# A change to a kernel

A Trainium2 kernel in raw Bass. Each change is traced through the code before it is run; then its result is given, and at the end why.

## The inputs

From the reference program:

~~~python
kernel_name = 'mk_decoder_postln_d1_seqx_r8_1fe567'
~~~

The reference program's inputs, by name, type and shape:

~~~text
x: float32 [32, 128, 128]
ctx_1024: float32 [32, 128, 128]
fside_BxS2_0: float32 [32, 128]
L0_attn_ln0_w: float32 [128]
L0_attn_ln0_b: float32 [128]
L0_attn_ln1_w: float32 [4, 128]
L0_attn_ln1_b: float32 [4, 128]
L0_attn_ln2_w: float32 [4, 128]
L0_attn_ln2_b: float32 [4, 128]
L0_attn_time_decay: float32 [4, 128]
L0_attn_time_first: float32 [4, 128]
L0_attn_tmk: float32 [4, 128]
L0_attn_tmv: float32 [4, 128]
L0_attn_tmr: float32 [4, 128]
L0_attn_Wk: float32 [4, 128, 128]
L0_attn_Wv: float32 [4, 128, 128]
L0_attn_Wr: float32 [4, 128, 128]
L0_attn_Wo: float32 [4, 128, 128]
L0_attn_cmk: float32 [4, 128]
L0_attn_cmr: float32 [4, 128]
L0_attn_Wck: float32 [4, 512, 128]
L0_attn_Wcv: float32 [4, 128, 512]
L0_attn_Wcr: float32 [4, 128, 128]
L0_xattn_Wq: float32 [128, 128]
L0_xattn_Wk: float32 [128, 128]
L0_xattn_Wv: float32 [128, 128]
L0_xattn_Wo: float32 [128, 128]
L0_ffn_router_W: float32 [2, 128, 6]
L0_ffn_router_b: float32 [2, 6]
L0_ffn_gate_bias: float32 [2, 6]
L0_ffn_exp_Wup: float32 [6, 128, 128]
L0_ffn_exp_bup: float32 [6, 128]
L0_ffn_exp_Wg: float32 [6, 128, 128]
L0_ffn_exp_bg: float32 [6, 128]
L0_ffn_exp_Wdown: float32 [6, 128, 128]
L0_ffn_exp_bdown: float32 [6, 128]
L0_ffn_share_Wup: float32 [128, 256]
L0_ffn_share_bup: float32 [256]
L0_ffn_share_Wg: float32 [128, 128]
L0_ffn_share_bg: float32 [128]
L0_ffn_share_Wdown: float32 [128, 128]
L0_ffn_share_bdown: float32 [128]
L0_ffn_norm_w: float32 [2, 128]
~~~

## The kernel

This version passes the check below. Parts that the changes do not touch are left out, as marked.

~~~python
from contextlib import ExitStack
import concourse.bass as bass
from concourse import mybir
P = 128
LAYERS = 4
ROWS = 4
N = ROWS * P
PAD = P + 1
STREAMS = 2
HEADS = 16
HEAD = P // HEADS
GROUPS = HEADS // 4
DIAG = 4 * 64 + HEAD
EXPERTS = 6
SHARED = 2
ROUNDS = 2
FF = 4
EPS = 1e-5
RMS_EPS = 1e-6
FAR = -1e38
TOP = 40.0
F32 = mybir.dt.float32
F32R = mybir.dt.float32r
ALU = mybir.AluOpType
ACT = mybir.ActivationFunctionType
AX = mybir.AxisListType
VEC = {name: 4 * n for n, name in enumerate(
    ["ln1_w", "ln1_b", "ln2_w", "ln2_b", "decay", "first", "tmk", "tmv", "tmr", "cmk", "cmr"])}
VEC_BUP, VEC_SBUP, VEC_BG, VEC_SBG, VEC_N = 44, 50, 52, 58, 59
WR, WK, WV, WO, WCR, WCK, WCV, LAYER_W = 0, 1, 2, 3, 4, 5, 9, 13
UNITS = SHARED + EXPERTS
ROW_LN0W, ROW_LN0B, ROW_NORM, ROW_RB, ROW_GB = 0, P, 2 * P, 4 * P, 4 * P + ROUNDS * EXPERTS
ROW_N = ROW_GB + ROUNDS * EXPERTS
WROWS = 2 * EXPERTS + SHARED
SIGNALS = [
    "x_loaded", "ctx_loaded", "bias_loaded", "stored",
    "var", "rstd", "xn", "xT", "h", "mixed", "r_ready", "k_ready", "v_ready", "sr", "kp", "args",
    "decays", "den", "inv", "act_own", "rwkv", "wo", "mixed2", "kf", "relu", "squared", "cr", "sig", "cv", "x_new",
    "qT", "kT", "vT", "k_kept", "high", "low", "v_kept", "windows", "dup", "dup_out", "dup_out2", "bias_split", "s_ready", "s_max",
    "mT", "mT_out", "st_ready", "probs", "pv", "heads_out", "logs", "inverse", "divided", "attn",
    "gate", "gate_max", "gate_exp", "w_split", "wT", "wT_out", "up", "h_out", "g_ready", "silu", "wb", "t_out",
    "z_part", "z_done",
    "next_var", "next_rstd",
]
def network(nc, xs, ctxT, biasT, bias_rows, wl, wx, we, wrout, vec, rows, bdown, const, dup, out):
    PAIRS = out.shape[0] // (ROWS * STREAMS)
    with ExitStack() as ctx:
        def sb(name, shape, dt=F32):
            return ctx.enter_context(nc.sbuf_tensor(name, shape, dt))
        def per_stream(name, shape, dt=F32):
            return [sb(f"{name}{s}", shape, dt) for s in range(STREAMS)]
        W = sb("W", [P, LAYERS * LAYER_W, P])
        WX = sb("WX", [P, 5, P])
        WE = sb("WE", [P, UNITS * 3, P])
        WROUT = sb("WROUT", [P, ROUNDS * EXPERTS])
        VECS = sb("VECS", [P, VEC_N])
        ROWB = sb("ROWB", [P, ROW_N])
        BDOWN = sb("BDOWN", [WROWS, P])
        CONST = sb("CONST", [P, P + 64])
        IDENT = CONST[:, 0:P]
        LOWER = CONST[:, P:P + EXPERTS * EXPERTS]
        PART = CONST[:, P + 36:P + 37]
        NEGEYE = CONST[:, P + 48:P + 48 + GROUPS]
        DUP = sb("DUP", [P, 4 * GROUPS, P], F32R)
        ONES2 = sb("ONES2", [P, P], F32R)
        WSEL = sb("WSEL", [WROWS, EXPERTS], F32R)
        NEGW = sb("NEGW", [P, LAYERS])
        ZTOP = sb("ZTOP", [P, LAYERS])
        WPAD = sb("WPAD", [P, LAYERS, ROWS * PAD])
        HALF = sb("HALF", [P, ROWS])
# ... lines 71 to 87 left out
        cv = per_stream("cv", [P, ROWS, PAD])
        sa = per_stream("sa", [P, ROWS, PAD])
        sbb = per_stream("sbb", [P, ROWS, PAD])
        num = per_stream("num", [P, ROWS, P])
        kf = per_stream("kf", [P, FF, N])
# ... lines 93 to 114 left out
        ps = [ctx.enter_context(nc.psum_tensor(f"ps{s}", [P, 4, N], F32)) for s in range(STREAMS)]
        def inner(t):
            return t[:, :, 1:PAD]
        def before(t):
            return t[:, :, 0:P]
        def windows(s, at):
            v = vz[s][:, :].rearrange("p (t r) -> p t r", r=DIAG)[:, :, 0:4 * 64]
            return v.rearrange("p t (g c) -> p t g c", c=64)[:, :, :, at:at + HEAD]
        def flat(t):
            return t[:, :, :].rearrange("p b t -> p (b t)")
        ee = den = dh
        zz = [inner(t) for t in pp]
        bhi = lo
        wT = [t[0:WROWS, :] for t in hi]
        xa = xn
        xT = mr
        probs = kf
        x1 = [t[:, 2, :].rearrange("p (b t) -> p b t", b=ROWS) for t in kf]
        vals = dh
        brow = [t[:, FF - 1, :] for t in kf]
        mT = [t[:, :].rearrange("p (g t) -> p g t", t=P) for t in hi]
        heads = [[mk[s][:, :], mv[s][:, :]] for s in range(STREAMS)]
        inv = [[sr[s][:, :], num[s][:, :, :].rearrange("p b t -> p (b t)")] for s in range(STREAMS)]
        h_e = [[mk[s][:, :], dh[s][:, :, :].rearrange("p b t -> p (b t)")] for s in range(STREAMS)]
        silu_e = [[mv[s][:, :], num[s][:, :, :].rearrange("p b t -> p (b t)")] for s in range(STREAMS)]
        t_e = [[sr[s][:, :], kf[s][:, 0, :]] for s in range(STREAMS)]
        setup = {n: ctx.enter_context(nc.semaphore("set_" + n)) for n in
                 ("loads", "dup_loads", "pads", "consts", "own", "half", "wx", "we")}
        w_loaded = [ctx.enter_context(nc.semaphore(f"w_loaded{l}")) for l in range(LAYERS)]
        sig = {n: [ctx.enter_context(nc.semaphore(f"{n}{s}")) for s in range(STREAMS)] for n in SIGNALS}
        dve_own = [ctx.enter_context(nc.semaphore(f"dve_own{s}")) for s in range(STREAMS)]
        used = [q for pair in sig.values() for q in pair] + dve_own
        def slots():
            for k in range(2 * LAYERS + 1):
                time_mix = (k % 2, k // 2) if k < 2 * LAYERS else None
                channel_mix = ((k - 1) % 2, (k - 1) // 2) if k else None
                yield time_mix, channel_mix
        def load_x(sp, s, first):
            sp.dma_start(x0[s][:, :, :], xs[bass.ds(first, ROWS), :, :].rearrange("b t c -> t b c")).then_inc(
                sig["x_loaded"][s], 16)
        steps = [0, 0]
        def done(s, ins):
            ins.then_inc(dve_own[s], 1)
            steps[s] += 1
            return steps[s]
        def ahead_stats(dve, s, src):
            for b in range(ROWS):
                n = done(s, nc.vector.bn_stats(next_stats[s][:, b, :], src[s][:, b, :]))
            dve.wait_ge(dve_own[s], n)
            for b in range(ROWS):
                n = done(s, nc.vector.bn_aggr(next_mvar[s][:, b, :], next_stats[s][:, b, :]))
            dve.wait_ge(dve_own[s], n)
            nc.vector.tensor_scalar(next_veps[s][:, :], next_mvar[s][:, :, 1], EPS, None, ALU.add).then_inc(
                sig["next_var"][s], 1)
        def ahead_norm(dve, s):
            dve.wait_ge(sig["next_rstd"][s], 1)
            for b in range(ROWS):
                n = done(s, nc.vector.tensor_scalar(x1[s][:, b, :], x0[s][:, b, :], next_mvar[s][:, b, 0:1],
                                                    next_rstd[s][:, b:b + 1], ALU.subtract, ALU.mult))
            dve.wait_ge(dve_own[s], n)
            row = ROWB[:, ROW_LN0W:ROW_LN0W + P].unsqueeze(1).broadcast_to([P, ROWS, P])
            n = done(s, nc.vector.tensor_tensor(x1[s], x1[s], row, ALU.mult))
            dve.wait_ge(dve_own[s], n)
            row = ROWB[:, ROW_LN0B:ROW_LN0B + P].unsqueeze(1).broadcast_to([P, ROWS, P])
            n = done(s, nc.vector.tensor_tensor(x1[s], x1[s], row, ALU.add))
            dve.wait_ge(dve_own[s], n)
        def ahead_root(pool, s, nth):
            pool.wait_ge(sig["next_var"][s], nth)
            nc.gpsimd.tensor_tensor(next_rstd[s][:, :], next_veps[s][:, :], HALF[:, :], ALU.pow).then_inc(
                sig["next_rstd"][s], 1)
        with nc.Block() as block:
            @block.sync
            def _(sp):
                for s in range(STREAMS):
                    load_x(sp, s, s * ROWS)
                sp.dma_start(VECS[:, :], vec).then_inc(setup["loads"], 16)
                sp.dma_start(ROWB[:, :], rows).then_inc(setup["loads"], 16)
                sp.dma_start(CONST[:, :], const).then_inc(setup["loads"], 16)
                for half in range(2):
                    sp.dma_start(kf[half][:, 0:2, :].rearrange("p a b -> p (a b)"), dup[:, half, :]).then_inc(
                        setup["dup_loads"], 16)
                sp.dma_start(BDOWN[:, :], bdown).then_inc(setup["dup_loads"], 16)
                sp.dma_start(WROUT[:, :], wrout).then_inc(setup["dup_loads"], 16)
            @block.scalar
            def _(act):
                for l in range(LAYERS):
                    if l == 1:
                        act.wait_ge(setup["loads"], 16 * 3)
                    act.dma_start(W[:, LAYER_W * l:LAYER_W * (l + 1), :], wl[:, LAYER_W * l:LAYER_W * (l + 1), :]
                                  ).then_inc(w_loaded[l], 16)
                act.dma_start(WX[:, :, :], wx).then_inc(setup["wx"], 16)
                act.dma_start(WE[:, :, :], we).then_inc(setup["we"], 16)
                nc.scalar.activation(NEGW[:, :], VECS[:, VEC["decay"]:VEC["decay"] + LAYERS], ACT.Exp).then_inc(
                    setup["own"], 1)
            @block.vector
            def _(dve):
                nc.vector.memset(HALF[:, :], -0.5).then_inc(setup["half"], 1)
                for s in range(STREAMS):
                    dve.wait_ge(sig["x_loaded"][s], 16)
                    ahead_stats(dve, s, x0)
                dve.wait_ge(setup["loads"], 16 * 3)
                for s in range(STREAMS):
                    ahead_norm(dve, s)
                    ahead_stats(dve, s, x1)
                nc.vector.tensor_copy(ONES2[:, :], CONST[:, P + 38:P + 39].broadcast_to([P, P]))
                nc.vector.tensor_copy(WSEL[:, :], CONST[0:WROWS, P + 40:P + 40 + EXPERTS])
                nc.vector.tensor_scalar(ZTOP[:, :], VECS[:, VEC["first"]:VEC["first"] + LAYERS], -1.0, TOP,
                                        ALU.mult, ALU.add)
                for s in range(STREAMS):
                    nc.vector.memset(wts[s][:, :, 2 * EXPERTS:WROWS], 1.0)
                dve.wait_ge(setup["own"], 1)
                dve.wait_ge(setup["pads"], 1)
                for l in range(LAYERS):
                    nc.vector.tensor_scalar(WPAD[:, l, :], WPAD[:, l, :], NEGW[:, l:l + 1], None,
                                            ALU.subtract).then_inc(setup["consts"], 1)
                dve.wait_ge(setup["consts"], LAYERS)
                wp = WPAD[:, :, :].rearrange("p l (b t) -> p (l b) t", t=PAD)
                nc.vector.memset(wp[:, :, 0:1], FAR)
                dve.wait_ge(setup["dup_loads"], 16 * 4)
                for half in range(2):
                    nc.vector.tensor_copy(
                        DUP[:, 2 * GROUPS * half:2 * GROUPS * (half + 1), :].rearrange("p a b -> p (a b)"),
                        kf[half][:, 0:2, :].rearrange("p a b -> p (a b)"))
            @block.gpsimd
            def _(pool):
                nc.gpsimd.memset(WPAD[:, :, :], 0.0).then_inc(setup["pads"], 1)
                pool.wait_ge(setup["half"], 1)
                for s in range(STREAMS):
                    ahead_root(pool, s, 1)
                for s in range(STREAMS):
                    nc.gpsimd.memset(hp[s][:, :, 0:1], 0.0)
                    nc.gpsimd.memset(kp[s][:, :, 0:1], FAR)
                    nc.gpsimd.memset(smax[s][:, :, :], 0.0)
                    nc.gpsimd.memset(vz[s][:, :], 0.0).then_inc(setup["pads"], 1)
                    pool.wait_ge(setup["pads"], s + 2)
                    nc.gpsimd.memset(windows(s, 32), 1.0)
                    for t in (aa, cc, cv):
                        nc.gpsimd.memset(t[s][:, :, 0:1], 0.0)
                for s in range(STREAMS):
                    ahead_root(pool, s, 2)
        nc.all_engine_barrier(sems_to_clear=range(used[0].num, used[-1].num + 1))
        with nc.Fori(0, PAIRS) as pair:
            with nc.Block() as block:
                both = range(STREAMS)
                @block.sync
                def _(sp):
                    for s in both:
                        first = pair * (STREAMS * ROWS) + s * ROWS
                        sp.dma_start(ctxs[s][:, :], ctxT[:, bass.ds(first * P, N)]).then_inc(
                            sig["ctx_loaded"][s], 16)
                        sp.dma_start(kbias[s][:, :], biasT[:, bass.ds(first, ROWS)]).then_inc(
                            sig["bias_loaded"][s], 16)
                    for s in both:
                        first = pair * (STREAMS * ROWS) + s * ROWS
                        sp.wait_ge(sig["cv"][s], LAYERS)
                        sp.dma_start(brow[s][:, :], bias_rows[:, bass.ds(first * P, N)]).then_inc(
                            sig["bias_loaded"][s], 16)
                    for s in both:
                        sp.wait_ge(sig["var"][s], 2 * LAYERS)
                        load_x(sp, s, pair * (STREAMS * ROWS) + (STREAMS + s) * ROWS)
                    for s in both:
                        first = pair * (STREAMS * ROWS) + s * ROWS
                        sp.wait_ge(sig["xn"][s], 2 * LAYERS + 4)
                        sp.dma_start(out[bass.ds(first, ROWS), :, :].rearrange("b t c -> t b c"), xn[s][:, :, :]
                                     ).then_inc(sig["stored"][s], 16)
                    for s in both:
                        sp.wait_ge(sig["stored"][s], 16)
                @block.gpsimd
                def _(pool):
                    norms = 2 * LAYERS + 1 + ROUNDS + 1
                    order = []
                    for time_mix, channel_mix in slots():
                        order += [part[0] for part in (time_mix, channel_mix) if part]
                    seen = [0, 0]
                    def root(s):
                        seen[s] += 1
                        pool.wait_ge(sig["var"][s], seen[s])
                        nc.gpsimd.tensor_tensor(rstd[s][:, :], veps[s][:, :], HALF[:, :], ALU.pow).then_inc(
                            sig["rstd"][s], 1)
                    for s in order:
                        root(s)
                    for s in both:
                        for tile in inv[s]:
                            nc.gpsimd.memset(tile, 0.0)
                    for b in range(ROWS):
                        for s in both:
                            pool.wait_ge(sig["v_kept"][s], 1)
                            if b:
                                pool.wait_ge(sig["pv"][s], b)
                            nc.gpsimd.tensor_copy(windows(s, 0), vals[s][:, b, :].rearrange(
                                "p (t g d) -> p t g d", g=4, d=HEAD)).then_inc(
                                sig["windows"][s], 1)
                    for n in range(norms - seen[0]):
                        for s in both:
                            root(s)
                        if n < 2:
                            for s in both:
                                ahead_root(pool, s, n + 1)
                @block.tensor
                def _(pe):
                    def transposes(s, src, bank):
                        for b in range(ROWS):
                            last = nc.tensor.transpose(ps[s][:, bank, b * P:(b + 1) * P], src[s][:, b, :], IDENT)
                        return last
                    def token_major(s, src, w, bank, first=True, stop=True):
                        for b in range(ROWS):
                            last = nc.tensor.matmul(ps[s][:, bank, b * P:(b + 1) * P], src[:, b * P:(b + 1) * P], w,
                                                    start=first and b == 0, stop=stop, skip_group_check=True)
                        return last
                    def product(s, w, src, bank, start=True, stop=True):
                        return nc.tensor.matmul(ps[s][:, bank, :], w, src, start=start, stop=stop)
                    def features(c, m, f):
                        product(c, W[:, LAYER_W * m + WCK + f, :], mk[c][:, :], f).then_inc(sig["kf"][c], 1)
                    def features_out(c, m, f):
                        pe.wait_ge(sig["squared"][c], FF * m + f + 1)
                        return token_major(c, kf[c][:, f, :], W[:, LAYER_W * m + WCV + f, :], 1, f == 0, f == FF - 1)
                    for time_mix, channel_mix in slots():
# ... lines 332 to 369 left out
                    def scores(s, rows_of, cols_of, toks):
                        for t in range(GROUPS):
                            for g in range(4):
                                part = slice(32 * g, 32 * g + 32)
                                last = nc.tensor.matmul(ps[s][:, g, t * P:(t + 1) * P], rows_of[s][part, t, toks],
                                                        cols_of[s][part, t, toks], start=False, stop=t == GROUPS - 1,
                                                        skip_group_check=True)
                        return last
# ... lines 378 to 417 left out
                    def turn_maxima(s, b):
                        pe.wait_ge(sig["s_max"][s], b + 1)
                        nc.tensor.transpose(ps[s][:, 0, 0:P], smax[s][:, :, :].rearrange("p g t -> p (g t)"),
                                            IDENT).then_inc(sig["mT"][s], 1)
                    def scores_by_key(s, b):
                        pe.wait_ge(sig["mT_out"][s], b + 1)
                        for g in range(4):
                            parts = slice(32 * g, 32 * g + GROUPS)
                            nc.tensor.matmul(ps[s][:, g, :], ONES2[parts, :],
                                             mT[s][parts, :, :].rearrange("p t q -> p (t q)"),
                                             start=True, stop=False, skip_group_check=True)
                        scores(s, ks, qs, slice(b * P, (b + 1) * P)).then_inc(sig["st_ready"][s], 1)
                    def weighted(s, b):
                        pe.wait_ge(sig["probs"][s], b + 1)
                        pe.wait_ge(sig["windows"][s], b + 1)
                        for g in range(4):
                            for t in range(GROUPS):
                                at = 64 * (4 * t + g)
                                half = 64 * (g % 2)
                                last = nc.tensor.matmul(
                                    ps[s][half:half + 64, 0, (g // 2) * P:(g // 2 + 1) * P],
                                    vz[s][:, at:at + 64], probs[s][:, g, t * P:(t + 1) * P],
                                    start=g < 2 and t == 0, stop=t == GROUPS - 1, skip_group_check=True)
                        last.then_inc(sig["pv"][s], 1)
# ... lines 442 to 455 left out
                    for j in range(ROUNDS):
# ... lines 457 to 462 left out
                        def up(u):
                            for s in both:
                                if u:
                                    pe.wait_ge(sig["h_out"][s], UNITS * j + u)
                                else:
                                    pe.wait_ge(sig["h"][s], 2 * LAYERS + 2 + j)
                                product(s, WE[:, u, :], xT[s][:, :], 0).then_inc(sig["up"][s], 1)
                        def gate(u):
                            n = UNITS * j + u
                            for s in both:
                                pe.wait_ge(sig["h_out"][s], n + 1)
                                if n:
                                    pe.wait_ge(sig["silu"][s], n)
                                product(s, WE[:, UNITS + u, :], h_e[s][u % 2], 1).then_inc(sig["g_ready"][s], 1)
                        up(0)
                        for s in both:
                            for b in range(ROWS):
                                last = nc.tensor.matmul(ps[s][:, 2, b * EXPERTS:(b + 1) * EXPERTS],
                                                        xT[s][:, b * P:(b + 1) * P],
                                                        WROUT[:, j * EXPERTS:(j + 1) * EXPERTS],
                                                        start=b == 0, stop=True, skip_group_check=True)
                            last.then_inc(sig["gate"][s], 1)
                        gate(0)
                        up(1)
                        for u in range(UNITS):
                            n = UNITS * j + u
                            if u == SHARED:
                                for s in both:
                                    pe.wait_ge(sig["w_split"][s], j + 1)
                                    for b in range(ROWS):
                                        last = nc.tensor.transpose(ps[s][0:WROWS, 2, b * P:(b + 1) * P], wts[s][:, b, :],
                                                                   IDENT)
                                    last.then_inc(sig["wT"][s], 1)
                            if u >= SHARED:
                                for s in both:
                                    if u == SHARED:
                                        pe.wait_ge(sig["wT_out"][s], j + 1)
                                    else:
                                        pe.wait_ge(sig["t_out"][s], n)
                                    product(s, WSEL[:, u - SHARED:u - SHARED + 1].broadcast_to([WROWS, P]), wT[s][:, :],
                                            2).then_inc(sig["wb"][s], 1)
                            if u < UNITS - 1:
                                gate(u + 1)
                            for s in both:
                                pe.wait_ge(sig["t_out"][s], n + 1)
                                token_major(s, t_e[s][u % 2], WE[:, 2 * UNITS + u, :], 3, u == 0, False).then_inc(
                                    sig["z_part"][s], 1)
                            if u < UNITS - 2:
                                up(u + 2)
                        for s in both:
                            for b in range(ROWS):
# ... lines 514 to 518 left out
                def _(act):
                    def vecs(name, l):
                        return VECS[:, VEC[name] + l:VEC[name] + l + 1]
                    def normed_h(s, l, half):
                        act.wait_ge(sig["xT"][s], 2 * l + half)
                        nc.scalar.activation(inner(hp[s]), ps[s][:, 0, :].rearrange("p (b t) -> p b t", t=P),
                                             ACT.Identity, scale=vecs(f"ln{half}_w", l),
                                             bias=vecs(f"ln{half}_b", l)).then_inc(sig["h"][s], 1)
                    def relu(c, m, f):
                        act.wait_ge(sig["kf"][c], FF * m + f + 1)
                        nc.scalar.activation(kf[c][:, f, :], ps[c][:, f, :], ACT.Relu).then_inc(sig["relu"][c], 1)
                    def square(c, m, f):
                        act.wait_ge(sig["relu"][c], FF * m + f + 1)
                        nc.scalar.activation(kf[c][:, f, :], kf[c][:, f, :], ACT.Square).then_inc(
                            sig["squared"][c], 1)
                    for time_mix, channel_mix in slots():
# ... lines 535 to 540 left out
                        if time_mix:
                            act.wait_ge(sig["k_ready"][s], l + 1)
                            nc.scalar.activation(inner(kp[s]), ps[s][:, 1, :].rearrange("p (b t) -> p b t", t=P),
                                                 ACT.Identity).then_inc(sig["kp"][s], 1)
                            act.wait_ge(sig["r_ready"][s], l + 1)
                            nc.scalar.activation(sr[s][:, :], ps[s][:, 3, :], ACT.Sigmoid).then_inc(sig["sr"][s], 1)
# ... lines 547 to 549 left out
                        if time_mix:
                            nc.scalar.preload_act_table_set("natural_log_exp_and_others")
                            act.wait_ge(sig["args"][s], 3 * l + 1)
                            nc.scalar.activation(inner(cc[s]), inner(cc[s]), ACT.Exp).then_inc(sig["decays"][s], 1)
                            act.wait_ge(sig["args"][s], 3 * l + 2)
                            nc.scalar.activation(inner(aa[s]), inner(aa[s]), ACT.Exp, scale=-1.0).then_inc(
# ... lines 556 to 558 left out
                                sig["decays"][s], 1)
                            if channel_mix:
                                relu(c, m, 0)
                                relu(c, m, 1)
                        if channel_mix:
                            relu(c, m, 2)
                            relu(c, m, 3)
                            square(c, m, 0)
                            square(c, m, 1)
                        if time_mix:
                            act.wait_ge(sig["den"][s], l + 1)
                            nc.scalar.activation(den[s][:, :, :], den[s][:, :, :], ACT.Ln).then_inc(
                                sig["act_own"][s], 1)
                            act.wait_ge(sig["act_own"][s], l + 1)
                            nc.scalar.activation(den[s][:, :, :], den[s][:, :, :], ACT.Exp, scale=-1.0).then_inc(
                                sig["inv"][s], 1)
                        if channel_mix:
                            square(c, m, 2)
                            square(c, m, 3)
                            act.wait_ge(sig["cr"][c], m + 1)
                            nc.scalar.activation(sr[c][:, :], ps[c][:, 0, :], ACT.Sigmoid).then_inc(sig["sig"][c], 1)
                    for s in both:
                        act.wait_ge(sig["xT"][s], 2 * LAYERS + 1)
                        nc.scalar.activation(xT[s][:, :], ps[s][:, 0, :], ACT.Identity).then_inc(sig["h"][s], 1)
                    for s in both:
                        act.wait_ge(sig["vT"][s], 1)
                        nc.scalar.activation(vals[s][:, :, :], ps[s][:, 3, :].rearrange("p (b c) -> p b c", b=ROWS),
                                             ACT.Identity).then_inc(sig["v_kept"][s], 1)
                    for which in range(2):
                        for s in both:
# ... lines 589 to 594 left out
                            source = ps[s][:, 1, :] if which == 0 else mv[s][:, :]
                            nc.scalar.activation(hi[s][:, :], source, ACT.Identity).then_inc(sig["high"][s], 1)
                            if which == 0:
                                act.wait_ge(sig["kT"][s], 1)
                                nc.scalar.activation(mv[s][:, :], ps[s][:, 2, :], ACT.Identity).then_inc(
                                    sig["k_kept"][s], 1)
                        for s in both:
                            dst = ks if which else qs
                            for t in range(0, GROUPS, 2):
                                act.wait_ge(sig["dup"][s], GROUPS * which + t + 1)
                                nc.scalar.activation(dst[s][:, t, :], ps[s][:, t, :], ACT.Identity).then_inc(
                                    sig["dup_out"][s], 1)
                    nc.scalar.preload_act_table_set("natural_log_exp_and_others")
                    def exponentials(s, b):
                        act.wait_ge(sig["st_ready"][s], b + 1)
                        act.wait_ge(sig["bias_loaded"][s], 32)
                        if b:
                            act.wait_ge(sig["pv"][s], b)
                        nc.scalar.activation(probs[s][:, :, :].rearrange("p a b -> p (a b)"),
                                             ps[s][:, :, :].rearrange("p a b -> p (a b)"), ACT.Exp,
                                             bias=kbias[s][:, b:b + 1], scale=HEAD ** -0.5).then_inc(
                            sig["probs"][s], 1)
                    def heads_to_sbuf(s, b):
                        act.wait_ge(sig["pv"][s], b + 1)
                        for k in range(2):
                            last = nc.scalar.activation(heads[s][k][:, b * P:(b + 1) * P],
                                                        ps[s][:, 0, k * P:(k + 1) * P], ACT.Identity)
                        last.then_inc(sig["heads_out"][s], 1)
                    def logs(s, b):
                        act.wait_ge(sig["heads_out"][s], b + 1)
                        act.wait_ge(sig["windows"][s], 1)
                        for k in range(2):
                            for q in (0, 64):
                                last = nc.scalar.activation(inv[s][k][q:q + 32, b * P:(b + 1) * P],
                                                            heads[s][k][q + 32:q + 64, b * P:(b + 1) * P], ACT.Ln)
                        last.then_inc(sig["logs"][s], 1)
# ... lines 631 to 637 left out
                    for s in both:
                        act.wait_ge(sig["logs"][s], ROWS)
                        for k in range(2):
                            nc.scalar.activation(inv[s][k], inv[s][k], ACT.Exp, scale=-1.0).then_inc(
                                sig["inverse"][s], 1)
                    for j in range(ROUNDS):
                        for s in both:
                            act.wait_ge(sig["xT"][s], 2 * LAYERS + 2 + j)
                            nc.scalar.activation(xT[s][:, :], ps[s][:, 0, :], ACT.Identity).then_inc(sig["h"][s], 1)
                        def up_out(u):
                            n = UNITS * j + u
                            at = VEC_SBUP + u if u < SHARED else VEC_BUP + u - SHARED
                            for s in both:
                                act.wait_ge(sig["up"][s], n + 1)
                                if n > 1:
                                    act.wait_ge(sig["t_out"][s], n - 1)
                                nc.scalar.activation(h_e[s][u % 2], ps[s][:, 0, :], ACT.Identity,
                                                     bias=VECS[:, at:at + 1]).then_inc(sig["h_out"][s], 1)
                        up_out(0)
                        for u in range(UNITS):
                            n = UNITS * j + u
                            at = VEC_SBG if u < SHARED else VEC_BG + u - SHARED
                            for s in both:
                                act.wait_ge(sig["g_ready"][s], n + 1)
                                nc.scalar.activation(silu_e[s][u % 2], ps[s][:, 1, :], ACT.Silu,
                                                     bias=VECS[:, at:at + 1]).then_inc(sig["silu"][s], 1)
                            if u < UNITS - 1:
                                up_out(u + 1)
                            if u == 0:
                                for s in both:
                                    act.wait_ge(sig["gate_max"][s], j + 1)
                                    nc.scalar.activation(gt[s][:, :, :], gt[s][:, :, :], ACT.Exp).then_inc(
                                        sig["gate_exp"][s], 1)
                            if u == SHARED:
                                for s in both:
                                    act.wait_ge(sig["wT"][s], j + 1)
                                    nc.scalar.activation(wT[s], ps[s][0:WROWS, 2, :], ACT.Identity).then_inc(
                                        sig["wT_out"][s], 1)
                @block.vector
                def _(dve):
                    norms = [0, 0]
                    halves = [0, 0]
                    steps[:] = [0, 0]
                    def need(s, n):
                        dve.wait_ge(dve_own[s], n)
                    def variances(s, src, eps, rms=False):
                        for b in range(ROWS):
                            n = done(s, nc.vector.bn_stats(stats[s][:, b, :], src[s][:, b, :]))
                        need(s, n)
                        for b in range(ROWS):
                            n = done(s, nc.vector.bn_aggr(mvar[s][:, b, :], stats[s][:, b, :]))
                        need(s, n)
                        if rms:
                            n = done(s, nc.vector.tensor_tensor(msq[s][:, :], mvar[s][:, :, 0], mvar[s][:, :, 0],
# ... lines 692 to 698 left out
                    def normed(s, dst, src):
                        norms[s] += 1
                        dve.wait_ge(sig["rstd"][s], norms[s])
                        for b in range(ROWS):
                            last = nc.vector.tensor_scalar(dst[s][:, b, :], src[s][:, b, :], mvar[s][:, b, 0:1],
                                                           rstd[s][:, b:b + 1], ALU.subtract, ALU.mult)
                        return last
                    def vecs(name, l):
                        return VECS[:, VEC[name] + l:VEC[name] + l + 1]
                    def back(s, l, n):
                        dve.wait_ge(sig["h"][s], 2 * l + n)
                        need(s, done(s, nc.vector.tensor_tensor(dh[s][:, :, :], inner(hp[s]), before(hp[s]),
                                                                ALU.subtract)))
                    def mix(s, l, dst, name):
                        return nc.vector.scalar_tensor_tensor(
                            dst[s][:, :].rearrange("p (b t) -> p b t", t=P), dh[s][:, :, :], vecs(name, l),
                            before(hp[s]), ALU.mult, ALU.add)
                    for time_mix, channel_mix in slots():
# ... lines 717 to 738 left out
                        if channel_mix and not time_mix:
                            mix(c, m, mr, "cmr").then_inc(sig["mixed2"][c], 1)
                        if time_mix:
                            dve.wait_ge(sig["kp"][s], l + 1)
# ... lines 743 to 752 left out
                            if channel_mix:
                                mix(c, m, mr, "cmr").then_inc(sig["mixed2"][c], 1)
                            v = ps[s][:, 2, :].rearrange("p (b t) -> p b t", t=P)
                            dve.wait_ge(sig["v_ready"][s], l + 1)
                            dve.wait_ge(sig["decays"][s], 3 * l + 1)
                            n_cv = done(s, nc.vector.tensor_tensor(inner(cv[s]), inner(cc[s]), v, ALU.mult))
                            dve.wait_ge(sig["decays"][s], 3 * l + 2)
                            n_b = done(s, nc.vector.tensor_tensor_scan(flat(sbb[s]), flat(aa[s]), flat(cc[s]), 0.0,
                                                                       ALU.mult, ALU.add))
                            dve.wait_ge(sig["decays"][s], 3 * l + 3)
                            done(s, nc.vector.tensor_tensor(num[s][:, :, :], zz[s], v, ALU.mult))
                            need(s, n_b)
                            nc.vector.tensor_tensor(den[s][:, :, :], zz[s], before(sbb[s]), ALU.add).then_inc(
                                sig["den"][s], 1)
                            need(s, n_cv)
                            n_a = done(s, nc.vector.tensor_tensor_scan(flat(sa[s]), flat(aa[s]), flat(cv[s]), 0.0,
                                                                       ALU.mult, ALU.add))
                            need(s, n_a)
                            need(s, done(s, nc.vector.tensor_tensor(num[s][:, :, :], num[s][:, :, :], before(sa[s]),
                                                                    ALU.add)))
                            dve.wait_ge(sig["sr"][s], l + 1)
                            n_sr = done(s, nc.vector.tensor_tensor(
                                num[s][:, :, :], num[s][:, :, :], sr[s][:, :].rearrange("p (b t) -> p b t", t=P),
                                ALU.mult))
                            dve.wait_ge(sig["inv"][s], l + 1)
                            need(s, n_sr)
                            nc.vector.tensor_tensor(num[s][:, :, :], num[s][:, :, :], den[s][:, :, :],
                                                    ALU.mult).then_inc(sig["rwkv"][s], 1)
                        if time_mix:
                            dve.wait_ge(sig["wo"][s], l + 1)
                            need(s, done(s, nc.vector.tensor_tensor(
                                x[s][:, :, :], x[s][:, :, :] if l else x1[s], ps[s][:, 0, :].rearrange("p (b t) -> p b t", t=P),
                                ALU.add)))
                            variances(s, x, EPS)
                        if channel_mix:
                            dve.wait_ge(sig["sig"][c], m + 1)
                            dve.wait_ge(sig["cv"][c], m + 1)
                            need(c, done(c, nc.vector.tensor_tensor(sr[c][:, :], sr[c][:, :], ps[c][:, 1, :],
                                                                    ALU.mult)))
# ... lines 792 to 799 left out
                    for s in both:
# ... lines 801 to 806 left out
                        nc.vector.tensor_tensor(bsp[s][:, :], brow[s][:, :], bhi[s][:, :].bitcast(F32),
                                                ALU.subtract).then_inc(sig["bias_split"][s], 1)
                    for which in range(2):
                        for s in both:
# ... lines 811 to 824 left out
                    def maxima(s, b):
                        dve.wait_ge(sig["s_ready"][s], b + 1)
                        nc.vector.tensor_reduce(smax[s][:, :, 0:GROUPS],
                                                ps[s][:, :, :].rearrange("p g (t k) -> p g t k", k=P),
                                                AX.X, ALU.max).then_inc(sig["s_max"][s], 1)
                    def maxima_to_blocks(s, b):
                        dve.wait_ge(sig["mT"][s], b + 1)
                        nc.vector.tensor_tensor(mT[s][:, :, :],
                                                ps[s][:, 0, 0:P].unsqueeze(1).broadcast_to([P, GROUPS, P]),
                                                NEGEYE.unsqueeze(2).broadcast_to([P, GROUPS, P]),
                                                ALU.mult).then_inc(sig["mT_out"][s], 1)
# ... lines 836 to 851 left out
                    for j in range(ROUNDS):
# ... lines 853 to 856 left out
                        for s in both:
                            dve.wait_ge(sig["gate"][s], j + 1)
                            need(s, done(s, nc.vector.tensor_tensor(
                                gt[s][:, :, :], ps[s][:, 2, 0:ROWS * EXPERTS].rearrange("p (b e) -> p b e", e=EXPERTS),
# ... lines 861 to 882 left out
                                                                    ALU.add)))
                            need(s, done(s, nc.vector.tensor_reduce(gmax[s][:, :], gt[s][:, :, :], AX.X, ALU.max)))
                            nc.vector.tensor_tensor(gt[s][:, :, :], gt[s][:, :, :],
                                                    gmax[s][:, :].unsqueeze(2).broadcast_to([P, ROWS, EXPERTS]),
                                                    ALU.subtract).then_inc(sig["gate_max"][s], 1)
                        for u in range(UNITS):
                            n = UNITS * j + u
                            for s in both:
                                dve.wait_ge(sig["silu"][s], n + 1)
                                if n > 1:
                                    dve.wait_ge(sig["z_part"][s], n - 1)
                                mul = nc.vector.tensor_tensor(t_e[s][u % 2], silu_e[s][u % 2], h_e[s][u % 2], ALU.mult)
                                if u < SHARED:
                                    mul.then_inc(sig["t_out"][s], 1)
                                else:
                                    halves[s] = done(s, mul)
                            if u == 0:
                                for s in both:
                                    dve.wait_ge(sig["gate_exp"][s], j + 1)
                                    need(s, done(s, nc.vector.tensor_reduce(gmax[s][:, :], gt[s][:, :, :], AX.X, ALU.add)))
                                    need(s, done(s, nc.vector.reciprocal(gmax[s][:, :], gmax[s][:, :])))
                                    need(s, done(s, nc.vector.tensor_tensor(
                                        gt[s][:, :, :], gt[s][:, :, :],
                                        gmax[s][:, :].unsqueeze(2).broadcast_to([P, ROWS, EXPERTS]), ALU.mult)))
                                    need(s, done(s, nc.vector.tensor_copy(whi[s][:, :, :], gt[s][:, :, :])))
                                    n1 = done(s, nc.vector.tensor_copy(wts[s][:, :, 0:EXPERTS], whi[s][:, :, :].bitcast(F32)))
                                    need(s, n1)
                                    nc.vector.tensor_tensor(wts[s][:, :, EXPERTS:2 * EXPERTS], gt[s][:, :, :],
                                                            whi[s][:, :, :].bitcast(F32), ALU.subtract).then_inc(
                                        sig["w_split"][s], 1)
                            if u >= SHARED:
                                for s in both:
                                    need(s, halves[s])
                                    dve.wait_ge(sig["wb"][s], EXPERTS * j + u - SHARED + 1)
                                    nc.vector.tensor_tensor(t_e[s][u % 2], t_e[s][u % 2], ps[s][:, 2, :],
                                                            ALU.mult).then_inc(sig["t_out"][s], 1)
                            if u > SHARED:
                                step, s = divmod(u - SHARED - 1, STREAMS)
                                if (j, step) == (0, 0):
                                    dve.wait_ge(sig["x_loaded"][s], 16)
                                    ahead_stats(dve, s, x0)
                                elif (j, step) == (0, 1):
                                    ahead_norm(dve, s)
                                elif (j, step) == (1, 0):
                                    ahead_stats(dve, s, x1)
                        for s in both:
                            src = x if j else xa
                            dve.wait_ge(sig["z_done"][s], j + 1)
# ... lines 931 to 934 left out
                        for s in both:
                            norms[s] += 1
                            dve.wait_ge(sig["rstd"][s], norms[s])
                            for b in range(ROWS):
                                last = nc.vector.scalar_tensor_tensor(
                                    x[s][:, b, :], x[s][:, b, :], rstd[s][:, b:b + 1],
                                    ROWB[:, ROW_NORM + j * P:ROW_NORM + (j + 1) * P], ALU.mult, ALU.mult)
                            last.then_inc(sig["x_new"][s], 1)
                    for s in both:
                        dve.wait_ge(sig["x_new"][s], ROUNDS)
                        need(s, done(s, nc.vector.tensor_tensor(x[s][:, :, :], x[s][:, :, :], xa[s][:, :, :],
                                                                ALU.add)))
# ... lines 947 to 950 left out
def kernel(**inputs):
# ... lines 952 to 959 left out
    def chunks(w):
        return [w[:, i:i + P] for i in range(0, w.shape[1], P)]
# ... lines 962 to 965 left out
    wo = np.zeros((2, P, P), np.float32)
# ... lines 967 to 970 left out
    wx = [t[n].T for n in ("Wq", "Wk", "Wv")] + list(wo)
    we = chunks(f["share_Wup"]) + list(f["exp_Wup"]) + [f["share_Wg"]] * SHARED + list(f["exp_Wg"])
# ... lines 973 to 1006 left out
    args = [nc.dram_tensor(n, v.shape, mb.dt.from_np(v.dtype), kind="ExternalInput").ap() for n, v in arrays.items()]
    out = nc.dram_tensor("out", a["x"].shape, F32, kind="ExternalOutput").ap()
# ... lines 1009 to 1012 left out
~~~

## The check

Each version is built for the chip and then run in the instruction-level simulator with its race detector on. The run must end, and the outputs must be finite and agree with the reference within bounds. A version can fail by a data race, a semaphore race, a deadlock, NaN or inf, wrong values, a read of memory that it has not written, or a refusal by the build. The simulator fills memory that was never written with NaN and refuses most reads of bytes that still belong to an earlier tile.

## Change 1, to the kernel above

~~~diff
--- before.py
+++ after.py
@@ -35,10 +35,10 @@
 SIGNALS = [
     "x_loaded", "ctx_loaded", "bias_loaded", "stored",
     "var", "rstd", "xn", "xT", "h", "mixed", "r_ready", "k_ready", "v_ready", "sr", "kp", "args",
-    "decays", "den", "inv", "act_own", "rwkv", "wo", "mixed2", "kf", "relu", "squared", "cr", "sig", "cv", "x_new",
+    "decays", "den", "inv", "rwkv", "wo", "mixed2", "kf", "relu", "squared", "cr", "sig", "cv", "x_new",
     "qT", "kT", "vT", "k_kept", "high", "low", "v_kept", "windows", "dup", "dup_out", "dup_out2", "bias_split", "s_ready", "s_max",
     "mT", "mT_out", "st_ready", "probs", "pv", "heads_out", "logs", "inverse", "divided", "attn",
-    "gate", "gate_max", "gate_exp", "w_split", "wT", "wT_out", "up", "h_out", "g_ready", "silu", "wb", "t_out",
+    "gate", "gate_max", "gate_exp", "w_split", "wT", "wT_out", "up", "h_out", "g_ready", "silu", "wb", "wb_kept", "t_half", "t_out",
     "z_part", "z_done",
     "next_var", "next_rstd",
 ]
@@ -137,9 +137,10 @@
         inv = [[sr[s][:, :], num[s][:, :, :].rearrange("p b t -> p (b t)")] for s in range(STREAMS)]
         h_e = [[mk[s][:, :], dh[s][:, :, :].rearrange("p b t -> p (b t)")] for s in range(STREAMS)]
         silu_e = [[mv[s][:, :], num[s][:, :, :].rearrange("p b t -> p (b t)")] for s in range(STREAMS)]
+        wb_e = [[flat(sa[s])[:, 0:N], flat(sbb[s])[:, 0:N]] for s in range(STREAMS)]
         t_e = [[sr[s][:, :], kf[s][:, 0, :]] for s in range(STREAMS)]
         setup = {n: ctx.enter_context(nc.semaphore("set_" + n)) for n in
-                 ("loads", "dup_loads", "pads", "consts", "own", "half", "wx", "we")}
+                 ("loads", "dup_loads", "pads", "own", "half", "wx", "we")}
         w_loaded = [ctx.enter_context(nc.semaphore(f"w_loaded{l}")) for l in range(LAYERS)]
         sig = {n: [ctx.enter_context(nc.semaphore(f"{n}{s}")) for s in range(STREAMS)] for n in SIGNALS}
         dve_own = [ctx.enter_context(nc.semaphore(f"dve_own{s}")) for s in range(STREAMS)]
@@ -226,8 +227,8 @@
                 dve.wait_ge(setup["pads"], 1)
                 for l in range(LAYERS):
                     nc.vector.tensor_scalar(WPAD[:, l, :], WPAD[:, l, :], NEGW[:, l:l + 1], None,
-                                            ALU.subtract).then_inc(setup["consts"], 1)
-                dve.wait_ge(setup["consts"], LAYERS)
+                                            ALU.subtract).then_inc(setup["own"], 1)
+                dve.wait_ge(setup["own"], LAYERS + 1)
                 wp = WPAD[:, :, :].rearrange("p l (b t) -> p (l b) t", t=PAD)
                 nc.vector.memset(wp[:, :, 0:1], FAR)
                 dve.wait_ge(setup["dup_loads"], 16 * 4)
@@ -304,12 +305,28 @@
                             nc.gpsimd.tensor_copy(windows(s, 0), vals[s][:, b, :].rearrange(
                                 "p (t g d) -> p t g d", g=4, d=HEAD)).then_inc(
                                 sig["windows"][s], 1)
-                    for n in range(norms - seen[0]):
+                    def scaled(s, j, u):
+                        nth = EXPERTS * j + u - SHARED + 1
+                        pool.wait_ge(sig["t_half"][s], nth)
+                        pool.wait_ge(sig["wb_kept"][s], nth)
+                        nc.gpsimd.tensor_tensor(t_e[s][u % 2], t_e[s][u % 2], wb_e[s][u % 2], ALU.mult).then_inc(
+                            sig["t_out"][s], 1)
+                    for s in both:
+                        root(s)
+                    for j in range(ROUNDS):
+                        for u in range(SHARED, UNITS):
+                            for s in both:
+                                scaled(s, j, u)
+                            if j == 0 and u == SHARED + 3:
+                                for s in both:
+                                    ahead_root(pool, s, 1)
                         for s in both:
                             root(s)
-                        if n < 2:
+                        if j == ROUNDS - 1:
                             for s in both:
-                                ahead_root(pool, s, n + 1)
+                                ahead_root(pool, s, 2)
+                    for s in both:
+                        root(s)
                 @block.tensor
                 def _(pe):
                     def transposes(s, src, bank):
@@ -498,7 +515,7 @@
                                     if u == SHARED:
                                         pe.wait_ge(sig["wT_out"][s], j + 1)
                                     else:
-                                        pe.wait_ge(sig["t_out"][s], n)
+                                        pe.wait_ge(sig["wb_kept"][s], EXPERTS * j + u - SHARED)
                                     product(s, WSEL[:, u - SHARED:u - SHARED + 1].broadcast_to([WROWS, P]), wT[s][:, :],
                                             2).then_inc(sig["wb"][s], 1)
                             if u < UNITS - 1:
@@ -568,8 +585,8 @@
                         if time_mix:
                             act.wait_ge(sig["den"][s], l + 1)
                             nc.scalar.activation(den[s][:, :, :], den[s][:, :, :], ACT.Ln).then_inc(
-                                sig["act_own"][s], 1)
-                            act.wait_ge(sig["act_own"][s], l + 1)
+                                sig["inv"][s], 1)
+                            act.wait_ge(sig["inv"][s], 2 * l + 1)
                             nc.scalar.activation(den[s][:, :, :], den[s][:, :, :], ACT.Exp, scale=-1.0).then_inc(
                                 sig["inv"][s], 1)
                         if channel_mix:
@@ -673,10 +690,16 @@
                                     act.wait_ge(sig["wT"][s], j + 1)
                                     nc.scalar.activation(wT[s], ps[s][0:WROWS, 2, :], ACT.Identity).then_inc(
                                         sig["wT_out"][s], 1)
+                            if u >= SHARED:
+                                for s in both:
+                                    act.wait_ge(sig["wb"][s], EXPERTS * j + u - SHARED + 1)
+                                    if n >= SHARED + 2:
+                                        act.wait_ge(sig["t_out"][s], n - 1)
+                                    nc.scalar.activation(wb_e[s][u % 2], ps[s][:, 2, :], ACT.Identity).then_inc(
+                                        sig["wb_kept"][s], 1)
                 @block.vector
                 def _(dve):
                     norms = [0, 0]
-                    halves = [0, 0]
                     steps[:] = [0, 0]
                     def need(s, n):
                         dve.wait_ge(dve_own[s], n)
@@ -774,7 +797,7 @@
                             n_sr = done(s, nc.vector.tensor_tensor(
                                 num[s][:, :, :], num[s][:, :, :], sr[s][:, :].rearrange("p (b t) -> p b t", t=P),
                                 ALU.mult))
-                            dve.wait_ge(sig["inv"][s], l + 1)
+                            dve.wait_ge(sig["inv"][s], 2 * l + 2)
                             need(s, n_sr)
                             nc.vector.tensor_tensor(num[s][:, :, :], num[s][:, :, :], den[s][:, :, :],
                                                     ALU.mult).then_inc(sig["rwkv"][s], 1)
@@ -892,10 +915,7 @@
                                 if n > 1:
                                     dve.wait_ge(sig["z_part"][s], n - 1)
                                 mul = nc.vector.tensor_tensor(t_e[s][u % 2], silu_e[s][u % 2], h_e[s][u % 2], ALU.mult)
-                                if u < SHARED:
-                                    mul.then_inc(sig["t_out"][s], 1)
-                                else:
-                                    halves[s] = done(s, mul)
+                                mul.then_inc(sig["t_out" if u < SHARED else "t_half"][s], 1)
                             if u == 0:
                                 for s in both:
                                     dve.wait_ge(sig["gate_exp"][s], j + 1)
@@ -910,12 +930,6 @@
                                     nc.vector.tensor_tensor(wts[s][:, :, EXPERTS:2 * EXPERTS], gt[s][:, :, :],
                                                             whi[s][:, :, :].bitcast(F32), ALU.subtract).then_inc(
                                         sig["w_split"][s], 1)
-                            if u >= SHARED:
-                                for s in both:
-                                    need(s, halves[s])
-                                    dve.wait_ge(sig["wb"][s], EXPERTS * j + u - SHARED + 1)
-                                    nc.vector.tensor_tensor(t_e[s][u % 2], t_e[s][u % 2], ps[s][:, 2, :],
-                                                            ALU.mult).then_inc(sig["t_out"][s], 1)
                             if u > SHARED:
                                 step, s = divmod(u - SHARED - 1, STREAMS)
                                 if (j, step) == (0, 0):
~~~

### Trace

1. The diff in order.
- SIGNALS: `act_own` goes, `wb_kept` and `t_half` come.
- Aliases: `wb_e` = first 512 columns of `sa` and `sbb`. `setup` loses `consts`.
- Setup on VectorE: the WPAD increments move to `own`, wait `LAYERS + 1`.
- Pool: new `scaled`, with `root` and `ahead_root` re-placed among the expert steps.
- PE: the bank 2 guard changes from `t_out` to `wb_kept`.
- ACT: Ln increments `inv`, waits `2 * l + 1`; new copy of bank 2 into `wb_e`.
- VectorE: `inv` wait becomes `2 * l + 2`; the product increments `t_out` or `t_half`; the second multiply with its waits on `halves` and `wb` is removed.

2. Semaphore total. SIGNALS held 70 names: 140, plus 2 `dve_own`, 8 setup, 4 `w_loaded`, or 154. Now 71 names: 142 + 2 + 7 + 4 = 155. The Trainium skill gives 256 per NeuronCore. What blocks and barriers take is not printed, but the growth is one. The clear range runs from `used[0]` to `used[-1]`, so the new pairs fall inside it.

3. Can `own` be met by the wrong increment? VectorE passes `wait_ge(setup["own"], 1)` before issuing its own four, so that 1 is ACT's Exp. The later wait for 5 needs ACT's one and all four layers. The memset of WPAD column 0 is therefore ordered after all four.

4. `inv`. Layer 0: Ln makes 1, ACT waits 1, Exp makes 2, VectorE waits 2. Layer 3: Ln makes 7, ACT waits 7, Exp makes 8, VectorE waits 8. No count can be reached without the latest instruction, since exactly that many were issued. The Ln to Exp dependency keeps its semaphore.

5. Are the `wb_e` bytes free? `sa` and `sbb` are [P, 4, 129], 516 columns, slice 0:512. Their printed readers are `before(sbb[s])` for `den` and `before(sa[s])` for `num`, in the layers. Those lead through `rwkv` and `wo` to the attention phase long before the first copy. The scans rewrite all 516 columns before reading, so no constant pad in them is lost, unlike `aa`, `cc`, `cv`. The aliases printed for the expert phase use `mk`, `mv`, `mr`, `sr`, `dh`, `num`, `kf`, `hi`, `xn`, none of them `sa` or `sbb`. The pair-end lines are not printed.

6. Legality of the new operands. ACT reads PSUM bank 2 and writes SBUF, both allowed. Pool reads `t_e` and `wb_e`, both SBUF, [P, 512], and writes SBUF; it touches no PSUM. Identity needs no separate expensive table. Pool's instruction is elementwise, so no core reads partitions another core wrote.

7. Bank 2. PE writes `wb` for u=2 after `wT_out`, whose ACT instruction read bank 2. For u=3, j=0 it waits `wb_kept` 1, the u=2 copy. For u=7, j=1 it waits 6 + 7 - 2 = 11, the u=6 copy (6 + 6 - 2 + 1 = 11). At j=1 the gate matmuls write bank 2 after PE has waited `t_out` 8, which Pool raised only after `wb_kept` 6. The last ACT read is thus over. VectorE reads bank 2 only for the gate, before `w_split`, and the transposes wait on that. No two engines meet in the bank.

8. `wb_e` reuse by ACT. n=4 waits `t_out` 3, meaning index 2, the reader of the same half, is done. n=7 waits 6, index 5. n=10 (j=1, u=2) waits 9, past Pool's index 7. n=2 and 3 skip the wait, and no earlier expert step used the tiles in this pair.

9. `t_e` reuse. VectorE's product at n writes `t_e[u % 2]` after `z_part` n-1. PE raised that after `t_out` n-1, so both Pool's rewrite and the matmul of index n-2 are over. Pool at u=2 waits `t_half` 1; at u=7, j=1, 12. VectorE gives 6 per round per stream, 12 in all. `h_e` and `silu_e`: ACT waits `t_out` n-1 in `up_out`, and Pool's increment follows `t_half`, so VectorE's reads have ended.

10. Is `t_out` a semaphore race, now that VectorE and Pool both raise it? Could `t_out` >= 2 be met by index 0 and Pool's index 2 while index 1 is pending? Pool's index 2 waits `wb_kept` 1, which waits `wb` 1. PE issues that product only after its `token_major` wait for `t_out` 2 at u=1. Hence index 1 has already landed. The same holds at 9 and 10 in round 1. VectorE's index 8 needs `silu` 9, `g_ready` 9 and `h_out` 9, behind the new `xT`, which needs `z_done` and so `t_out` 8. The increments are ordered through explicit waits.

11. Does the expert loop close into a cycle? At step u, ACT does silu(u), `up_out(u + 1)`, then the copy for u. `up(u + 1)` is issued by PE at the end of step u-1, after `t_out` index u-1. Pool supplies that from `wb_kept` u-1, which is ACT's previous step. The copy for u then waits on PE's product(u), which needs only `wb_kept` u-1 or `wT_out`. At u=2, `up_out(3)` needs `up(3)` from PE step 1, behind VectorE's `t_out` 2; `wT_out` then needs `w_split`, made at VectorE step 0 from ACT's step 0 `gate_exp`. At u=7 no further `up` is needed. No cycle.

12. Pool's moved roots. `norms` = 8 + 1 + 2 + 1 = 12; `order` gives 8 roots per stream, leaving 4. New code: one before the rounds, one after each round, one final: 1 + 2 + 1 = 4. The first follows the windows as before. Roots 10 and 11 serve the two scaling loops on `rstd` at the end of each round, and 12 serves the final sum. `variances` is partly left out, but 9 before round 0 fits the remaining counts. Scaled work for round 0 needs no root 10, and round 1's needs it already done.

13. `ahead_root(…, 1)` now follows u=5. VectorE runs `ahead_stats` at u=3 and 4, so `next_var` 1 exists. At u=5 and 6 it blocks in `ahead_norm` on `next_rstd` 1. Does Pool depend on VectorE past that block? Pool's u=5 steps need `t_half` 4 for both streams, and both products are issued before `ahead_norm` at u=5. ACT's u=5 copy needs `up(6)`, behind `t_out` index 4, independent of the block. So Pool arrives. `ahead_root(…, 2)` waits `next_var` 2 from j=1, u=3 and 4; no printed wait in this pair needs its result, and it comes after `ahead_norm`'s reads.

14. Removed VectorE waits. `need(s, halves[s])` and the `wb` wait protected only the removed multiply. `done` numbers are generated as issued, so the remaining `need` values shift consistently. The z sum still waits `z_done`, and `wts` and `gt` in round 1 are behind the round 0 chain.

15. Weighing. No certain or possible fault was found. The riskiest new access is Pool's in-place multiply of `t_e` with `t_out` shared between two producers; it is closed by PE's `pe.wait_ge(sig["t_out"][s], n + 1)` at u=1, ahead of the first `wb`, with `wb_kept` behind it. What remains is unprinted: dtypes of `sr`, pair-end lines, and the builder's own semaphore needs. The forecast is a pass.

Verdict before the run: it passes the check (chance of passing: 88 in 100).

### Result

The version passed the check. It also gave the right result on a Trainium2 chip.

## Why change 1 passed

A near version deadlocked:

~~~text
DeadlockException: Deadlock detected!
simulate(): machine quiescent with 17 timeline(s) still parked — deadlock:
  core 0 I-1557: parked on SemWait { wait: SyncWait { sync_type: semaphore, id: 227, ant_name: Some("wT_out0"), wait_mode: sem_ge_imm, wait_value: Some(1), wait_reg: None }, receive_overhead_ns: 29 }
  core 0 I-2402: parked on SemWait { wait: SyncWait { sync_type: semaphore, id: 237, ant_name: Some("wb0"), wait_mode: sem_ge_imm, wait_value: Some(1), wait_reg: None }, receive_overhead_ns: 8 }
[cut]
~~~

From that version to this one:

~~~diff
--- before.py
+++ after.py
@@ -314,6 +314,4 @@
                     for s in both:
                         root(s)
-                    for s in both:
-                        root(s)
                     for j in range(ROUNDS):
                         for u in range(SHARED, UNITS):
@@ -683,11 +681,4 @@
                             if u < UNITS - 1:
                                 up_out(u + 1)
-                            if u >= SHARED:
-                                for s in both:
-                                    act.wait_ge(sig["wb"][s], EXPERTS * j + u - SHARED + 1)
-                                    if n >= SHARED + 2:
-                                        act.wait_ge(sig["t_out"][s], n - 1)
-                                    nc.scalar.activation(wb_e[s][u % 2], ps[s][:, 2, :], ACT.Identity).then_inc(
-                                        sig["wb_kept"][s], 1)
                             if u == 0:
                                 for s in both:
@@ -700,4 +691,11 @@
                                     nc.scalar.activation(wT[s], ps[s][0:WROWS, 2, :], ACT.Identity).then_inc(
                                         sig["wT_out"][s], 1)
+                            if u >= SHARED:
+                                for s in both:
+                                    act.wait_ge(sig["wb"][s], EXPERTS * j + u - SHARED + 1)
+                                    if n >= SHARED + 2:
+                                        act.wait_ge(sig["t_out"][s], n - 1)
+                                    nc.scalar.activation(wb_e[s][u % 2], ps[s][:, 2, :], ACT.Identity).then_inc(
+                                        sig["wb_kept"][s], 1)
                 @block.vector
                 def _(dve):
~~~

Bank 2 is handed round a ring. At `u == SHARED`, ACT evacuates the transposed weights and raises `wT_out`. PE waits for it, issues the selector product and raises `wb`. ACT then copies bank 2 into `wb_e` and raises `wb_kept`. ACT's instructions run in queue order, so `act.wait_ge(sig["wb"][s], ...)` must stand after the `wT_out` activation. In this version it does: `if u >= SHARED` follows `if u == SHARED`.

The near version put the copy first. ACT parked on `wb0` >= 1 while PE parked on `wT_out0` >= 1, whose only source lay behind ACT's wait. The two printed lines name this pair; assigning them to ACT and PE follows from the code.

The near version also had a second pair of roots before the rounds. The tenth root would wait for `var` 10, apparently raised only after round 0's `z_done` (the `variances` call is left out). Pool's `scaled` multiplies, which z needs, would stand behind it, so this is likely a second cycle. It was not run alone, and the message is cut before any `var` line. Here one root stands before the rounds, one after each and one at the end: 8 + 1 + 2 + 1 = 12, the value of `norms`.

The trace in hindsight. The forecast was right. Steps 11 and 12 decided it, but step 11 left out the key order: it goes from `up_out(u + 1)` to "the copy for u" and never says that ACT raises `wT_out` between them.

Step 11's "needs only `wb_kept` u-1 or `wT_out`" is false for PE's queue: for u=3 the product also stands behind `token_major`'s wait for `t_out` 3. The loop still advances.

Step 7's "VectorE reads bank 2 only for the gate" is false kernel-wide: the layers read `v = ps[s][:, 2, :]`, and `maxima` reads all banks. It holds in the new expert loop.

Step 12 rested partly on the left-out `variances`. The result settles that doubt, the semaphore room and the unprinted dtypes for this build and the reported chip run.

To carry over. When a drain of a PSUM bank moves to an in-order engine that also feeds the matmul filling that bank, check that the feeding instruction is issued before the drain's wait, and count each norm root before the waits it would block.
